# Filler matmuls on TensorE between the groups of the attention edge loop

A Trainium2 kernel in raw Bass, reviewed for correctness before it was run.

## The reference

~~~python
import numpy as np
import jax
import jax.numpy as jnp
def _softmax(x, axis=-1):
    return jax.nn.softmax(x, axis=axis)
def _gelu(x):
    return jax.nn.gelu(x, approximate=True)
def _silu(x):
    return jax.nn.silu(x)
def _sigmoid(x):
    return jax.nn.sigmoid(x)
def _layernorm(x, axis=-1, eps=1e-05):
    m = jnp.mean(x, axis=axis, keepdims=True)
    v = jnp.var(x, axis=axis, keepdims=True)
    return (x - m) / jnp.sqrt(v + eps)
def _scatter_add(tgt, idx, src, axis=0):
    return tgt.at[idx].add(src)
def _segment_sum(src, seg, n):
    return jax.ops.segment_sum(src, seg, n)
kernel_name = 'mk_gnn_resnorm_d4_gnn_r32_f4661f'
def setup_inputs(seed: int=0):
    np.random.seed(seed)
    _w = jnp.asarray
    def _rec_inputs():
        import jax
        import jax.numpy as jnp
        _gk = jax.random.key(seed)
        x = -0.0003713 + 1 * jax.random.normal(jax.random.fold_in(_gk, 1), (3125, 128), jnp.float32)
        _s = jax.random.randint(jax.random.fold_in(_gk, 2), (25000,), 0, 3125, jnp.int32)
        _d = jax.random.randint(jax.random.fold_in(_gk, 3), (25000,), 0, 3125, jnp.int32)
        _loop = jnp.arange(3125, dtype=jnp.int32)
        src = jnp.concatenate([_s, _d, _loop])
        dst = jnp.concatenate([_d, _s, _loop])
        _o = jnp.argsort(dst, stable=True)
        src = src[_o]
        dst = dst[_o]
        edge_weight = 0.000452788 + 0.999756 * jax.random.normal(jax.random.fold_in(_gk, 13), (53125,), jnp.float32)
        return (x, src, dst, edge_weight)
    x, src, dst, edge_weight = _rec_inputs()
    def _L0_gnn_setup():
        import jax, jax.numpy as jnp
        import numpy as np
        EPS = 1e-05
        key = jax.random.key(seed)
        ks = jax.random.split(key, 6)
        N, E, C, L = (3125, 50000, 128, 4)
        x = jax.random.normal(ks[0], (N, C), dtype=jnp.float32)
        edge_index = jax.random.randint(ks[1], (2, E), 0, N, dtype=jnp.int64)
        Wl = jax.random.normal(ks[2], (L, C, C), dtype=jnp.float32) * (1.0 / np.sqrt(C))
        bl = jax.random.normal(ks[3], (L, C), dtype=jnp.float32) * 0.01
        Wr = jax.random.normal(ks[4], (L, C, C), dtype=jnp.float32) * (1.0 / np.sqrt(C))
        ln_w = jnp.ones((L, C), dtype=jnp.float32)
        ln_b = jnp.zeros((L, C), dtype=jnp.float32)
        return {'x': x, 'edge_index': edge_index, 'Wl': Wl, 'bl': bl, 'Wr': Wr, 'ln_w': ln_w, 'ln_b': ln_b}
    _L0_gnn_all = _L0_gnn_setup()
    _L0_gnn_in = {k: v for k, v in _L0_gnn_all.items() if k in ('Wl', 'bl', 'Wr', 'ln_w', 'ln_b')}
    del _L0_gnn_all
    def _L1_gnn_setup():
        import jax, jax.numpy as jnp
        import numpy as np
        N_NODES = 3125
        N_EDGES = 50000
        D_IN = 128
        D_OUT = 128
        key = jax.random.key(seed)
        k1, k2, k3, k4, k5 = jax.random.split(key, 5)
        x = jax.random.normal(k1, (N_NODES, D_IN), dtype=jnp.float32)
        edge_index = jax.random.randint(k2, (2, N_EDGES), 0, N_NODES, dtype=jnp.int64)
        edge_features = jax.random.normal(k3, (N_EDGES,), dtype=jnp.float32)
        bound = 1.0 / np.sqrt(D_IN)
        W = jax.random.uniform(k4, (D_OUT, D_IN), minval=-bound, maxval=bound, dtype=jnp.float32)
        b = jax.random.uniform(k5, (D_OUT,), minval=-bound, maxval=bound, dtype=jnp.float32)
        return {'x': x, 'edge_index': edge_index, 'edge_features': edge_features, 'W': W, 'b': b}
    _L1_gnn_all = _L1_gnn_setup()
    _L1_gnn_in = {k: v for k, v in _L1_gnn_all.items() if k in ('W', 'b')}
    del _L1_gnn_all
    def _L2_gnn_setup():
        import jax, jax.numpy as jnp
        import numpy as np
        N, E, DIM, H = (50000, 25000, 128, 8)
        HD = DIM // H
        EPS = 1e-05
        def _batch_norm(x, g, b):
            mean = jnp.mean(x, axis=0)
            var = jnp.mean((x - mean) ** 2, axis=0)
            return (x - mean) * jax.lax.rsqrt(var + EPS) * g + b
        key = jax.random.key(seed)
        ks = jax.random.split(key, 12)
        s = 1.0 / np.sqrt(DIM)
        inp = {'h': jax.random.normal(ks[0], (N, DIM), jnp.float32), 'src': jax.random.randint(ks[1], (E,), 0, N, jnp.int32), 'dst': jax.random.randint(ks[2], (E,), 0, N, jnp.int32), 'Wq': jax.random.normal(ks[3], (DIM, DIM), jnp.float32) * s, 'Wk': jax.random.normal(ks[4], (DIM, DIM), jnp.float32) * s, 'Wv': jax.random.normal(ks[5], (DIM, DIM), jnp.float32) * s, 'Wo': jax.random.normal(ks[6], (DIM, DIM), jnp.float32) * s, 'bo': jnp.zeros((DIM,), jnp.float32), 'bn1_g': jnp.ones((DIM,), jnp.float32), 'bn1_b': jnp.zeros((DIM,), jnp.float32), 'bn2_g': jnp.ones((DIM,), jnp.float32), 'bn2_b': jnp.zeros((DIM,), jnp.float32), 'W1': jax.random.normal(ks[7], (DIM, 2 * DIM), jnp.float32) * s, 'b1': jnp.zeros((2 * DIM,), jnp.float32), 'W2': jax.random.normal(ks[8], (2 * DIM, DIM), jnp.float32) * (1.0 / np.sqrt(2 * DIM)), 'b2': jnp.zeros((DIM,), jnp.float32)}
        return inp
    _L2_gnn_all = _L2_gnn_setup()
    _L2_gnn_in = {k: v for k, v in _L2_gnn_all.items() if k in ('Wq', 'Wk', 'Wv', 'Wo', 'bo', 'bn1_g', 'bn1_b', 'bn2_g', 'bn2_b', 'W1', 'b1', 'W2', 'b2')}
    del _L2_gnn_all
    def _L3_gnn_setup():
        import jax, jax.numpy as jnp
        import numpy as np
        N_NODES = 3125
        D_IN = 128
        D_OUT = 128
        N_EDGES = 50000
        key = jax.random.key(seed)
        k1, k2, k3, k4 = jax.random.split(key, 4)
        x = jax.random.normal(k1, (N_NODES, D_IN), dtype=jnp.float32)
        edges = jax.random.randint(k2, (2, N_EDGES), 0, N_NODES, dtype=jnp.int32)
        bound = 1.0 / np.sqrt(D_IN)
        W = jax.random.uniform(k3, (D_OUT, D_IN), minval=-bound, maxval=bound, dtype=jnp.float32)
        b = jax.random.uniform(k4, (D_OUT,), minval=-bound, maxval=bound, dtype=jnp.float32)
        return {'x': x, 'edges': edges, 'W': W, 'b': b}
    _L3_gnn_all = _L3_gnn_setup()
    _L3_gnn_in = {k: v for k, v in _L3_gnn_all.items() if k in ('W', 'b')}
    del _L3_gnn_all
    return {'x': x, 'src': src, 'dst': dst, 'edge_weight': edge_weight, 'L0_gnn_Wl': _L0_gnn_in['Wl'], 'L0_gnn_bl': _L0_gnn_in['bl'], 'L0_gnn_Wr': _L0_gnn_in['Wr'], 'L0_gnn_ln_w': _L0_gnn_in['ln_w'], 'L0_gnn_ln_b': _L0_gnn_in['ln_b'], 'L1_gnn_W': _L1_gnn_in['W'], 'L1_gnn_b': _L1_gnn_in['b'], 'L2_gnn_Wq': _L2_gnn_in['Wq'], 'L2_gnn_Wk': _L2_gnn_in['Wk'], 'L2_gnn_Wv': _L2_gnn_in['Wv'], 'L2_gnn_Wo': _L2_gnn_in['Wo'], 'L2_gnn_bo': _L2_gnn_in['bo'], 'L2_gnn_bn1_g': _L2_gnn_in['bn1_g'], 'L2_gnn_bn1_b': _L2_gnn_in['bn1_b'], 'L2_gnn_bn2_g': _L2_gnn_in['bn2_g'], 'L2_gnn_bn2_b': _L2_gnn_in['bn2_b'], 'L2_gnn_W1': _L2_gnn_in['W1'], 'L2_gnn_b1': _L2_gnn_in['b1'], 'L2_gnn_W2': _L2_gnn_in['W2'], 'L2_gnn_b2': _L2_gnn_in['b2'], 'L3_gnn_W': _L3_gnn_in['W'], 'L3_gnn_b': _L3_gnn_in['b']}
def reference(x, src, dst, edge_weight, L0_gnn_Wl, L0_gnn_bl, L0_gnn_Wr, L0_gnn_ln_w, L0_gnn_ln_b, L1_gnn_W, L1_gnn_b, L2_gnn_Wq, L2_gnn_Wk, L2_gnn_Wv, L2_gnn_Wo, L2_gnn_bo, L2_gnn_bn1_g, L2_gnn_bn1_b, L2_gnn_bn2_g, L2_gnn_bn2_b, L2_gnn_W1, L2_gnn_b1, L2_gnn_W2, L2_gnn_b2, L3_gnn_W, L3_gnn_b):
    import jax
    import jax.numpy as jnp
    def _L0_gnn_ref(x, edge_index, Wl, bl, Wr, ln_w, ln_b):
        import jax, jax.numpy as jnp
        import numpy as np
        EPS = 1e-05
        N = x.shape[0]
        src, dst = (edge_index[0], edge_index[1])
        deg = jax.ops.segment_sum(jnp.ones_like(dst, dtype=x.dtype), dst, num_segments=N)
        inv_deg = jnp.where(deg > 0, 1.0 / deg, 0.0)[:, None]
        for l in range(Wl.shape[0]):
            agg = jax.ops.segment_sum(x[src], dst, num_segments=N) * inv_deg
            h = agg @ Wl[l].T + bl[l] + x @ Wr[l].T
            mu = jnp.mean(h, axis=-1, keepdims=True)
            var = jnp.mean(jnp.square(h - mu), axis=-1, keepdims=True)
            h = (h - mu) * jax.lax.rsqrt(var + EPS) * ln_w[l] + ln_b[l]
            x = jax.nn.relu(h)
        return x
    def _L1_gnn_ref(x, edge_index, edge_features, W, b):
        import jax, jax.numpy as jnp
        import numpy as np
        N_NODES = 3125
        N_EDGES = 50000
        D_IN = 128
        D_OUT = 128
        src, dst = (edge_index[0], edge_index[1])
        n = x.shape[0]
        messages = x[src] @ W.T + b
        out = jax.ops.segment_sum(messages, dst, num_segments=n)
        counts = jax.ops.segment_sum(jnp.ones_like(dst, dtype=messages.dtype), dst, num_segments=n)
        counts = jnp.maximum(counts, 1.0)
        out = out / counts[:, None]
        return jax.nn.relu(out)
    def _L2_gnn_ref(h, src, dst, Wq, Wk, Wv, Wo, bo, bn1_g, bn1_b, bn2_g, bn2_b, W1, b1, W2, b2):
        import jax, jax.numpy as jnp
        import numpy as np
        N, E, DIM, H = (50000, 25000, 128, 8)
        HD = DIM // H
        EPS = 1e-05
        def _batch_norm(x, g, b):
            mean = jnp.mean(x, axis=0)
            var = jnp.mean((x - mean) ** 2, axis=0)
            return (x - mean) * jax.lax.rsqrt(var + EPS) * g + b
        n = h.shape[0]
        h_in1 = h
        hn = _batch_norm(h, bn1_g, bn1_b)
        Q = (hn @ Wq).reshape(n, H, HD)
        K = (hn @ Wk).reshape(n, H, HD)
        V = (hn @ Wv).reshape(n, H, HD)
        score = jnp.einsum('ehd,ehd->eh', K[src], Q[dst]) / np.sqrt(HD)
        score = jnp.clip(score, -5.0, 5.0)
        smax = jax.ops.segment_max(score, dst, num_segments=n)
        a = jnp.exp(score - smax[dst])
        asum = jax.ops.segment_sum(a, dst, num_segments=n)
        a = a / asum[dst]
        m = V[src] * a[:, :, None]
        wV = jax.ops.segment_sum(m, dst, num_segments=n).reshape(n, DIM)
        h2 = wV @ Wo + bo
        h2 = h_in1 + h2
        h_in2 = h2
        h3 = _batch_norm(h2, bn2_g, bn2_b)
        h3 = jax.nn.relu(h3 @ W1 + b1) @ W2 + b2
        return h_in2 + h3
    def _L3_gnn_ref(x, edges, W, b):
        import jax, jax.numpy as jnp
        import numpy as np
        N_NODES = 3125
        D_IN = 128
        D_OUT = 128
        N_EDGES = 50000
        num_nodes = x.shape[0]
        src, tgt = (edges[0], edges[1])
        aggregated = jax.ops.segment_sum(x[src], tgt, num_segments=num_nodes)
        counts = jax.ops.segment_sum(jnp.ones_like(tgt, dtype=x.dtype), tgt, num_segments=num_nodes)
        counts = jnp.maximum(counts, 1.0)
        combined = x + aggregated / counts[:, None]
        out = combined @ W.T + b
        return jax.nn.relu(out)
    edge_index = jnp.stack([src, dst])
    x = _layernorm(x + _L0_gnn_ref(x, edge_index, L0_gnn_Wl, L0_gnn_bl, L0_gnn_Wr, L0_gnn_ln_w, L0_gnn_ln_b), axis=-1)
    x = _layernorm(x + _L1_gnn_ref(x, edge_index, edge_weight, L1_gnn_W, L1_gnn_b), axis=-1)
    x = _layernorm(x + _L2_gnn_ref(x, src, dst, L2_gnn_Wq, L2_gnn_Wk, L2_gnn_Wv, L2_gnn_Wo, L2_gnn_bo, L2_gnn_bn1_g, L2_gnn_bn1_b, L2_gnn_bn2_g, L2_gnn_bn2_b, L2_gnn_W1, L2_gnn_b1, L2_gnn_W2, L2_gnn_b2), axis=-1)
    x = _layernorm(x + _L3_gnn_ref(x, edge_index, L3_gnn_W, L3_gnn_b), axis=-1)
    return x
_drawn_inputs = setup_inputs
def setup_inputs(seed=0):
    import zlib
    import numpy as np
    out = dict(_drawn_inputs(seed))
    spreads = {'L0_gnn_ln_w': (1.0, 0.2),
     'L0_gnn_ln_b': (0.0, 0.1),
     'L2_gnn_bo': (0.0, 0.1),
     'L2_gnn_bn1_g': (1.0, 0.2),
     'L2_gnn_bn1_b': (0.0, 0.1),
     'L2_gnn_bn2_g': (1.0, 0.2),
     'L2_gnn_bn2_b': (0.0, 0.1),
     'L2_gnn_b1': (0.0, 0.1),
     'L2_gnn_b2': (0.0, 0.1)}
    factors = {'L0_gnn_bl': 3.876}
    for name, (base, spread) in spreads.items():
        noise = np.random.default_rng([zlib.crc32(name.encode()), seed]).standard_normal(out[name].shape)
        drawn = base * np.exp(spread * noise) if base else spread * noise
        out[name] = jnp.asarray(drawn.astype(out[name].dtype))
    for name, factor in factors.items():
        out[name] = (out[name] * factor).astype(out[name].dtype)
    return out
~~~

## The kernel before

This version passed the check below.

Parts that the change does not touch are left out, as marked.

~~~python
import numpy as np
import concourse.bass as bass
from concourse import mybir
from contextlib import ExitStack, contextmanager
fp32, fp16, bf16, i32 = mybir.dt.float32, mybir.dt.float16, mybir.dt.bfloat16, mybir.dt.int32
ALU = mybir.AluOpType
ACT = mybir.ActivationFunctionType
AX = mybir.AxisListType
N, E, C = 3125, 53125, 128
HEADS, HD = 8, 16
TILE = 125
NT = N // TILE
LANES = 128
CH = -(-E // LANES)
CHP = CH + 24
ROWS, ROWG = 104, CH // 104
NO_NODE = 4000.0
WN = 5
NW = N // WN
WKEYS = WN * NT
WCODES = WN * N
WBLK = NW // TILE
BATCH = 4
NBATCH = -(-NW // BATCH)
OHR = 3
MAGIC = 12582912.0
FAR = 16777216.0
GWN = 25
GW = N // GWN
GKEYS = GWN * NT
SA = 13
GHALF = SA * GWN
BK = 5
GSTEPS = -(-CH // BK)
BLK = 500
NBLK = N // BLK
EPS = 1e-5
GRP = 4
NG = CH // GRP
VW = C + HEADS
# ... lines 41 to 48 left out
GTILES = [group_tiles(g) for g in range(NG)]
assert max(len(ts) for ts in GTILES) <= 2
FIRST_OF = [min(g for g in range(NG) if t in GTILES[g]) for t in range(NT)]
LAST_OF = [max(g for g in range(NG) if t in GTILES[g]) for t in range(NT)]
SPILL = 15
SPRAY = (slice(0, 112), slice(112, TILE))
ALPHA_LN = 4096.0
LN_BOUND = 11.4
# ... lines 57 to 80 left out
def build(nc, x, src, dst, Wl, bl, Wr, ln_w, ln_b, W1g, b1g, Wq, Wk, Wv, Wo, bo, bn1_g, bn1_b,
          bn2_g, bn2_b, W1, b1, W2, b2, W3g, b3g, out):
    ET = mybir.EngineType
    V, S, G, T = nc.vector, nc.scalar, nc.gpsimd, nc.tensor
    dram = lambda name, shape, dt: nc.dram_tensor(name, shape, dt, kind="Internal").ap()
# ... lines 86 to 95 left out
    with ctx:
        def sb(name, shape, dt, scope=ctx):
            return scope.enter_context(nc.sbuf_tensor(name, shape, dt))
        def sem(name):
            return ctx.enter_context(nc.semaphore(name))
        ps = [ctx.enter_context(nc.psum_tensor(f"bank{i}", [128, 512], fp32)) for i in range(8)]
# ... lines 102 to 134 left out
        with s1:
# ... lines 136 to 172 left out
            WT = t("WT", [128, 10, C], fp32)
# ... lines 174 to 204 left out
            FULL = (E - N3) // LANES
            REST = E - N3 - FULL * LANES
            CONSTS = 6
            SETUP_CONSTS = 10
# ... lines 209 to 215 left out
            with nc.Block() as block:
# ... lines 217 to 260 left out
                def _(pool):
                    iota = lambda o, pat, b, cm: G.iota(o, pattern=pat, base=b, channel_multiplier=cm,
                                                        allow_small_or_imprecise_dtypes=True)
                    iota(iota_f[:, :], [[1, 128]], 0, 0).then_inc(consts_ready, 1)
                    iota(iota_p[:, :], [[0, 1]], 0, 1).then_inc(consts_ready, 1)
# ... lines 266 to 287 left out
                def _(dve):
# ... lines 289 to 333 left out
                    st.run(V.tensor_reduce(out=absmax[0:TILE, 0:1], in_=xf[:, :, :], axis=AX.XY, op=ALU.max,
                                           apply_absolute_value=True))
                    V.tensor_copy(absmax[:, 1:2], absmax[:, 0:1]).then_inc(absmax_ready, 1)
                    def select(j):
# ... lines 338 to 358 left out
                    for l in range(3):
                        st.done(V.tensor_reduce(out=bound[:, l:l + 1], in_=lnw_all[:, l, :], axis=AX.X, op=ALU.max,
                                                apply_absolute_value=True))
                        st.done(V.tensor_reduce(out=bound[:, 4 + l:5 + l], in_=lnb_all[:, l, :], axis=AX.X, op=ALU.max,
                                                apply_absolute_value=True))
                    dve.wait_ge(sel_turned, WBLK)
                    decode(slice(split, NW), ps[7][:, 0:TILE], edge_ok[:, 7:8])
# ... lines 366 to 386 left out
                def _(pe):
                    pe.wait_ge(setup_step, SETUP_CONSTS)
                    T.matmul(ps[3][0:TILE, 0:8], zeros_h[0:1, 0:TILE], zeros_h[0:1, 0:8], start=True, stop=False, skip_group_check=True)
                    for g in range(ROWG):
                        pe.wait_ge(ended_ready, g + 1)
                        for j in range(WBLK):
                            last = T.matmul(ps[3][0:TILE, j:j + 1], ended[:, g, j * TILE:(j + 1) * TILE], ones_h[0:ROWS, 0:1],
                                            start=False, stop=(g == ROWG - 1), skip_group_check=True)
                    last.then_inc(chunk0_counted, 1)
                    pe.wait_ge(src_f, 1)
# ... lines 397 to 409 left out
                    pe.wait_ge(edge_ok_ready, 1)
                    T.matmul(ps[3][:, 8:10], ones[:, :], edge_ok[:, 4:6], start=True, stop=True, skip_group_check=True
                             ).then_inc(edge_ok_summed, 1)
        counts_all = sb("counts_all", [128, NT * N + 3], fp16)
        counts = counts_all[0:TILE, 0:NT * N].rearrange("p (s d) -> p s d", s=NT)
        s2 = ExitStack()
        with s2:
# ... lines 417 to 452 left out
            PER_BLK = BLK // (BATCH * WN)
            DEG_LAG = 3
# ... lines 455 to 459 left out
            with nc.Block() as block:
# ... lines 461 to 466 left out
                def _(pool):
                    G.iota(iota_k[:, :].rearrange("p (s d) -> p s d", d=GWN), pattern=[[1, NT], [NT, GWN]], base=0,
                           channel_multiplier=0, allow_small_or_imprecise_dtypes=True).then_inc(gen_consts, 1)
                    G.iota(win_off[:, :], pattern=[[-GKEYS, GW]], base=0, channel_multiplier=0,
                           allow_small_or_imprecise_dtypes=True).then_inc(gen_consts, 1)
                @block.vector
                def _(dve):
# ... lines 474 to 516 left out
                def _(pe):
# ... lines 518 to 526 left out
                    def window(w, slot):
                        a, b = banks(slot)
                        pe.wait_ge(window_free, w + 1)
                        for o in (a, b):
                            T.matmul(o, zeros[:, :], iota_k[:, 0:o.shape[1]], start=True, stop=False, skip_group_check=True)
                        with pe.Fori(0, GSTEPS) as i:
                            n = w * GSTEPS + i
                            for k in range(BK):
                                pe.wait_ge(pair_ready, n * BK + k + 2)
                                T.matmul(a, gen_sl[:, k, 0:TILE], gen_key[:, k, 0:GHALF], start=False, stop=False,
                                         skip_group_check=True)
                                T.matmul(b, gen_sl[:, k, 0:TILE], gen_key[:, k, GHALF:GKEYS], start=False,
                                         stop=False, skip_group_check=True).then_inc(pair_free, 1)
                        for o in (a, b):
                            last = T.matmul(o[:, 0:2], zeros[:, :], iota_k[:, 0:2], start=False, stop=True, skip_group_check=True)
                        last.then_inc(window_done, 1)
                    general = not_all_hit(ET.PE)
                    with pe.If(general <= 0):
                        for n in range(NBATCH):
# ... lines 546 to 548 left out
                            for i in range(in_batch(n)):
                                last = T.matmul(ps[n % 4][0:TILE, i * WKEYS:(i + 1) * WKEYS], oh_sl[n % OHR][:, :, i],
                                                oh_key[n % OHR][:, :, i], start=True, stop=True)
                            last.then_inc(batch_done, 1)
                            for b in degree_blocks_after(n):
# ... lines 554 to 597 left out
        PER = {
# ... lines 599 to 607 left out
        KINDS = ["sage", "sage", "sage", "sage_res", "message", "final"]
        PIN = [0, 1, 0, 1, 0, 1]
        W_AGG = [0, 1, 2, 3, 8, 9]
        W_SELF = [4, 5, 6, 7, None, 9]
        SEMS = {name: sem(name) for name in PER["sage"]}
        FROM_ONE = ("agg_scaled", "y_free", "y_done", "xt_copied", "out_done")
# ... lines 614 to 648 left out
        BIAS_STEPS = 9
# ... lines 650 to 665 left out
        def layers(ls):
            sl = ExitStack()
            with sl:
# ... lines 669 to 693 left out
                LOADS = {"sage": 5, "sage_res": 5, "message": 2, "final": 3}
                loaded = lambda l: 16 * sum(LOADS[KINDS[m]] for m in ls if m <= l)
                w_S = lambda name: SEMS[name]
                with nc.Block() as block:
                    @block.tensor
                    def _(pe):
# ... lines 700 to 721 left out
                        def project(l, b, nt, p):
# ... lines 723 to 725 left out
                            if own:
                                pe.wait_ge(bias_step, BIAS_STEPS * (ls.index(l) + 1))
                                T.matmul(y_ps[p][0:TILE, 0:nt * C], ones3[:, :],
                                         bias_rows[:, 0:nt, :].rearrange("p j c -> p (j c)"), start=True, stop=False, skip_group_check=True)
                                pe.wait_ge(w_S("xt_copied"), at("xt_copied", l, b, 1))
                            pe.wait_ge(w_S("agg_scaled"), at("agg_scaled", l, b, 1))
                            for j in range(nt):
                                y = y_ps[p][0:TILE, j * C:(j + 1) * C]
                                cols = slice(j * TILE, (j + 1) * TILE)
                                if own:
                                    T.matmul(y, xt_sb[:, cols], wt[:, 1, :], start=False, stop=False, skip_group_check=True)
                                last = T.matmul(y, agg_sb[:, cols], wt[:, 0, :], start=not own, stop=True, skip_group_check=own)
                            last.then_inc(w_S("y_done"), 1)
                        def turn_out(b, nt):
# ... lines 740 to 913 left out
                    def _(sp):
# ... lines 915 to 921 left out
                        for l in ls:
# ... lines 923 to 938 left out
                            if l == 0:
                                sp.wait_ge(deg_stored, 16)
                                sp.dma_start(has_edge[:, :], deg_d.rearrange("(t p) -> p t", p=TILE), allow_slow_non_contiguous=True
                                             ).then_inc(deg_cols, 16)
                                for rows in SPRAY:
# ... lines 944 to 969 left out
        Q = carve([TILE, NT + 1, C])
# ... lines 971 to 988 left out
        with s5:
            t = lambda name, shape, dt: sb(name, shape, dt, s5)
            RING = 4
            kv = carve([LANES, RING, GRP, 2 * C])
            prod = carve([LANES, GRP, C])
            VA = [carve([LANES, GRP, VW]) for _ in range(2)]
# ... lines 995 to 997 left out
            oh32 = [shared[:, :].rearrange("p (k n) -> p k n", k=GRP), t("oh32_1", [LANES, GRP, 2 * TILE], fp32)]
            iota_n = t("iota_n", [LANES, 2 * TILE], fp16)
            ident_h = t("ident_h", [LANES, LANES], fp16)
            idx = [t("idx0", [LANES, 2], i32)]
            score = [t(f"score{i}", [LANES, GRP * HEADS], fp32) for i in range(2)]
# ... lines 1003 to 1036 left out
            with s4:
# ... lines 1038 to 1052 left out
                with nc.Block() as block:
# ... lines 1054 to 1066 left out
                    def _(pool):
                        G.iota(iota_n[:, :], pattern=[[1, 2 * TILE]], base=0, channel_multiplier=0,
                               allow_small_or_imprecise_dtypes=True)
                        G.iota(win_start[:, :], pattern=[[-TILE, NT]], base=0, channel_multiplier=0,
                               allow_small_or_imprecise_dtypes=True)
                        pool.wait_ge(counts_saved, 32)
                        G.memset(acc[:, :, :], 0.0)
                        G.memset(oh32[1][:, :, :], 0.0)
                    @block.tensor
                    def _(pe):
                        pe.wait_ge(bn_in, 80)
                        for i, (b, d0, w, t0, nt) in enumerate(order):
# ... lines 1079 to 1081 left out
                            for j in range(nt):
# ... lines 1083 to 1087 left out
                                T.matmul(kv_ps[n % 3][0:TILE, 0:2 * C], hn, wkvq[:, 0:2, :].rearrange("p w c -> p (w c)"),
                                         start=True, stop=True)
                                T.matmul(ps[5 + n % 3][0:TILE, 0:C], hn, wkvq[:, 2, :], start=True, stop=True).then_inc(qkv_done, 1)
                    @block.vector
                    def _(dve):
# ... lines 1093 to 1102 left out
                        V.memset(Q[:, NT, :], 0.0)
                        V.tensor_copy(ident_h[:, :], ident[:, :])
                        dve.wait_ge(att_in, 48)
                        st = Steps(dve, acc_step)
# ... lines 1107 to 1115 left out
                    def _(act):
                        act.wait_ge(bn_var, 1)
                        S.activation(bcol[:, 2:3], bmv[:, 1:2], ACT.Sqrt, bias=eps_t[:, 0:1]).then_inc(bn_std, 1)
                        act.wait_ge(bn_ready, 1)
                        def norm(i):
                            act.wait_ge(x2_turned, min(i, NBLK) + NBLK if i >= 2 else NBLK + 1)
                            if i >= 2:
                                act.wait_ge(qkv_done, first_tile[i - 1])
                            w = order[i][2]
                            S.activation(hn_T[i % 2][:, 0:w], ps[2 + i % 2][:, 0:w], ACT.Identity,
                                         scale=bcol[:, 4:5], bias=bcol[:, 5:6]).then_inc(hn_ready, 1)
                        norm(0)
                        for i, (b, d0, w, t0, nt) in enumerate(order):
                            if i < NBLK:
                                norm(i + 1)
                            if i >= 2:
                                act.wait_ge(kv_out_done[i % 2], 32 * (i // 2))
                            for j in range(nt):
                                n = first_tile[i] + j
                                act.wait_ge(qkv_done, n + 1)
                                S.copy(kv_out[i % 2][:, j, :], kv_ps[n % 3][0:TILE, 0:2 * C]).then_inc(kv_copied, 1)
            tile_ps = [ps[4 + i][0:TILE, 0:VW] for i in range(2)]
            a_ps = [ps[7][:, 32 * i:32 * i + 32].rearrange("p (k h) -> p k h", h=HEADS) for i in range(2)]
            def windows_spanned(engine):
                return load_registers(nc, engine, flags[0:1, 0:4], NT)[1]
            with nc.Block() as block:
                @block.sync
                def _(sp):
                    sp.dma_start(q_d.rearrange("(t p) c -> p t c", p=TILE), Q[:, 0:NT, :]).then_inc(q_out_done, 16)
                    sp.dma_start(wo[:, :], Wo).then_inc(cols_in, 16)
                    for i, col in ((0, bn2_g), (1, bn2_b), (7, bo), (8, b1[0:C]), (9, b1[C:2 * C]), (10, b2)):
                        sp.dma_start(bcol6[:, i:i + 1], column(col)).then_inc(cols_in, 16)
                    sp.wait_ge(cols_in, 16 * 7)
                    sp.wait_ge(q_out_done, 16)
                @block.gpsimd
                def _(pool):
                    wide = windows_spanned(ET.Pool)
                    def gather(out_rows, table_d, index, signal):
                        G.indirect_dma_start(out=out_rows, out_offset=None, in_=table_d,
                                             in_offset=bass.IndirectOffsetOnAxis(ap=index, axis=0)).then_inc(signal, 16)
                    with pool.If(wide <= 1):
                        for g in range(NG):
                            if g >= RING:
                                pool.wait_ge(va_ready, g - RING + 1)
                            for k in range(GRP):
                                c = g * GRP + k
                                gather(kv[:, g % RING, k, :], kv_d, srcidx[:, c:c + 1], kv_in[g % RING])
                    with pool.Else():
                        pool.wait_ge(oh_ready, 1)
                        pool.sem_inc(pool_waits, 1)
                        pool.wait_ge(q_out_done, 16)
                        pool.sem_inc(pool_waits, 1)
                        with pool.Fori(0, CH) as c:
                            pool.wait_ge(gen_added, c * NT + 1)
                            pool.sem_inc(pool_waits, 1)
                            G.tensor_copy(idx[0][:, 0:1], srcidx[:, bass.ds(c, 1)]).then_inc(gen_idx, 1)
                            G.tensor_copy(idx[0][:, 1:2], qidx[:, bass.ds(c, 1)]).then_inc(gen_idx, 1)
                            pool.wait_ge(gen_idx, c * 2 + 2)
                            pool.sem_inc(pool_waits, 1)
                            gather(kv[:, 0, 0, :], kv_d, idx[0][:, 0:1], gen_in)
                            gather(kv[:, 0, 1, 0:C], q_d, idx[0][:, 1:2], gen_in)
                @block.vector
                def _(dve):
                    wide = windows_spanned(ET.DVE)
                    iota_ps = ps[6][:, 0:2 * TILE]
                    sums_ps = [ps[6][:, 256 + 32 * i:288 + 32 * i] for i in range(2)]
                    V.tensor_copy(iota_ps, iota_n[:, :])
                    V.memset(ps[4][:, :], 0.0).then_inc(att_consts, 1)
                    dve.sem_inc(gen_added, 1)
                    dve.wait_ge(att_consts, 1)
                    def one_hots(n):
                        shape = [LANES, GRP, len(GTILES[n]) * TILE]
                        V.tensor_tensor(oh16[:, n % 4, :, 0:shape[2]], iota_ps[:, 0:shape[2]].unsqueeze(1).to_broadcast(shape),
                                        reldst[:, n * GRP:(n + 1) * GRP].unsqueeze(2).to_broadcast(shape),
                                        ALU.is_equal).then_inc(oh_ready, 1)
                    with dve.If(wide <= 1):
                        one_hots(0)
                        one_hots(1)
                        for g in range(NG):
                            r = g % RING
                            dve.wait_ge(kv_in[r], (g // RING + 1) * 16 * GRP)
                            dve.wait_ge(qe_done, g + 1)
                            if g:
                                dve.wait_ge(score_sum, g)
                            V.tensor_tensor(prod[:, :, :], kv[:, r, :, 0:C],
                                            ps[2 + g % 2][:, 0:GRP * C].rearrange("p (k c) -> p k c", k=GRP),
                                            ALU.mult).then_inc(prod_ready, 1)
                            dve.wait_ge(prod_ready, g + 1)
                            V.tensor_reduce(out=sums_ps[g % 2], in_=prod[:, :, :].rearrange("p k (h c) -> p (k h) c", h=HEADS),
                                            axis=AX.X, op=ALU.add).then_inc(score_sum, 1)
                            dve.wait_ge(score_sum, g + 1)
                            V.tensor_scalar(score[g % 2][:, :], sums_ps[g % 2], 5.0, -5.0, ALU.min, ALU.max).then_inc(score_ready, 1)
                            if g + 2 < NG:
                                one_hots(g + 2)
                            dve.wait_ge(a_ready, g + 1)
                            V.tensor_tensor(VA[g % 2][:, :, 0:C].rearrange("p k (h c) -> p k h c", h=HEADS),
                                            kv[:, r, :, C:2 * C].rearrange("p k (h c) -> p k h c", h=HEADS),
                                            a_ps[g % 2].unsqueeze(3).to_broadcast([LANES, GRP, HEADS, HD]),
                                            ALU.mult).then_inc(va_ready, 1)
                    with dve.Else():
                        dve.sem_inc(oh_ready, 1)
                        with dve.Fori(0, CH) as c:
                            dve.wait_ge(gen_in, (c + 1) * 32)
                            V.tensor_tensor(prod[:, 0, :], kv[:, 0, 0, 0:C], kv[:, 0, 1, 0:C], ALU.mult).then_inc(prod_ready, 1)
                            V.tensor_scalar(rel_all[:, :], win_start[:, :], dst_l[:, bass.ds(c, 1)], None, ALU.add)
                            dve.wait_ge(prod_ready, c + 1)
                            V.tensor_reduce(out=score[0][:, 0:HEADS], in_=prod[:, 0, :].rearrange("p (h c) -> p h c", h=HEADS),
                                            axis=AX.X, op=ALU.add).then_inc(score_sum, 1)
                            dve.wait_ge(score_sum, c + 1)
                            V.tensor_scalar(score[0][:, 0:HEADS], score[0][:, 0:HEADS], 5.0, -5.0, ALU.min, ALU.max).then_inc(gen_score, 1)
                            dve.wait_ge(gen_a, c + 1)
                            V.tensor_tensor(VA[0][:, 0, 0:C].rearrange("p (h c) -> p h c", h=HEADS),
                                            kv[:, 0, 0, C:2 * C].rearrange("p (h c) -> p h c", h=HEADS),
                                            VA[0][:, 0, C:VW].unsqueeze(2).to_broadcast([LANES, HEADS, HD]), ALU.mult)
                            with dve.Fori(0, NT) as w:
                                dve.wait_ge(gen_added, c * NT + w + 1)
                                V.tensor_scalar(oh32[0][:, 0, 0:TILE], iota_n[:, 0:TILE], rel_all[:, bass.ds(w, 1)], None,
                                                ALU.is_equal).then_inc(gen_oh, 1)
                                dve.wait_ge(gen_seg, c * NT + w + 1)
                                V.tensor_tensor(acc[:, bass.ds(w, 1), :], acc[:, bass.ds(w, 1), :],
                                                ps[4][0:TILE, 0:VW].unsqueeze(1), ALU.add).then_inc(gen_added, 1)
                @block.tensor
                def _(pe):
                    pe.wait_ge(att_consts, 1)
                    wide = windows_spanned(ET.PE)
                    def turn(n):
                        pe.wait_ge(oh_ready, n + 1)
                        if n >= 2:
                            pe.wait_ge(ohT_ready, n - 1)
                        bank = ps[n % 2][:, :].bitcast(fp16)
                        for w in range(len(GTILES[n])):
                            for k in range(GRP):
                                last = T.transpose(bank[0:TILE, (w * GRP + k) * LANES:(w * GRP + k + 1) * LANES],
                                                   oh16[:, n % 4, k, w * TILE:(w + 1) * TILE], ident_h[:, :])
                        last.then_inc(tr_done, 1)
                    def pick(n):
                        pe.wait_ge(ohT_ready, n + 1)
                        if n >= 2:
                            pe.wait_ge(prod_ready, n - 1)
                        nw = len(GTILES[n])
                        for k in range(GRP):
                            for w in range(nw):
                                last = T.matmul(ps[2 + n % 2][:, k * C:(k + 1) * C], ohT[n % 2][:, w, k, :], Q[:, GTILES[n][w], :],
                                                start=(w == 0), stop=(w == nw - 1))
                        last.then_inc(qe_done, 1)
                    def sums(n):
                        pe.wait_ge(va_ready, n + 1)
                        pe.wait_ge(oh32_ready, n + 1)
                        for w, tile in enumerate(GTILES[n]):
                            if tile >= 2 and n == FIRST_OF[tile]:
                                pe.wait_ge(tile_taken, tile - 1)
                            for k in range(GRP):
                                last = T.matmul(tile_ps[tile % 2], oh32[n % 2][:, k, w * TILE:(w + 1) * TILE], VA[n % 2][:, k, :],
                                                start=(n == FIRST_OF[tile] and k == 0), stop=(n == LAST_OF[tile] and k == GRP - 1))
                        last.then_inc(seg_done, 1)
                    with pe.If(wide <= 1):
                        for n in range(2):
                            turn(n)
                            pick(n)
                        for g in range(NG):
                            if g + 2 < NG:
                                turn(g + 2)
                            if g:
                                sums(g - 1)
                            if g + 2 < NG:
                                pick(g + 2)
                        sums(NG - 1)
                    with pe.Else():
                        with pe.Fori(0, CH) as c:
                            with pe.Fori(0, NT) as w:
                                pe.wait_ge(gen_oh, c * NT + w + 1)
                                T.matmul(ps[4][0:TILE, 0:VW], oh32[0][:, 0, 0:TILE], VA[0][:, 0, :], start=True,
                                         stop=True).then_inc(gen_seg, 1)
                @block.scalar
                def _(act):
                    wide = windows_spanned(ET.Activation)
                    def copy_turned(n):
                        act.wait_ge(tr_done, n + 1)
                        if n >= 2:
                            act.wait_ge(qe_done, n - 1)
                        nw = len(GTILES[n])
                        S.copy(ohT[n % 2][:, 0:nw, :, :].rearrange("p w k n -> p (w k n)"),
                               ps[n % 2][:, :].bitcast(fp16)[0:TILE, 0:nw * GRP * LANES]).then_inc(ohT_ready, 1)
                    def widen(n):
                        act.wait_ge(oh_ready, n + 1)
                        if n >= 2:
                            act.wait_ge(seg_done, n - 1)
                        w = len(GTILES[n]) * TILE
                        S.copy(oh32[n % 2][:, :, 0:w], oh16[:, n % 4, :, 0:w]).then_inc(oh32_ready, 1)
                    def take_tiles(n):
                        done = [tile for tile in range(NT) if LAST_OF[tile] == n]
                        for tile in done:
                            act.wait_ge(seg_done, n + 1)
                            S.copy(acc[:, tile, :], tile_ps[tile % 2]).then_inc(tile_taken, 1)
                    with act.If(wide <= 1):
                        copy_turned(0)
                        copy_turned(1)
                        widen(0)
                        for g in range(NG):
                            act.wait_ge(score_ready, g + 1)
                            if g >= 2:
                                act.wait_ge(seg_done, g - 1)
                            by_head = score[g % 2][:, :].rearrange("p (k h) -> p k h", h=HEADS)
                            S.activation(a_ps[g % 2], by_head, ACT.Exp)
                            S.activation(VA[g % 2][:, :, C:VW], by_head, ACT.Exp).then_inc(a_ready, 1)
                            if g + 2 < NG:
                                copy_turned(g + 2)
                            if g + 1 < NG:
                                widen(g + 1)
                            if g:
                                take_tiles(g - 1)
                        take_tiles(NG - 1)
                    with act.Else():
                        with act.Fori(0, CH) as c:
                            act.wait_ge(gen_score, c + 1)
                            S.activation(VA[0][:, 0, C:VW], score[0][:, 0:HEADS], ACT.Exp).then_inc(gen_a, 1)
        arena_at[0] = arena_mid
        s6 = ExitStack()
        with s6:
            t = lambda name, shape, dt: sb(name, shape, dt, s6)
            wvT = [carve([C, BLK]) for _ in range(2)]
            h2T = parts_all[0][:, :, :, :].rearrange("p t h c -> p (t h c)").bitcast(fp32)
            rden = carve([TILE, NT, HEADS])
            w1 = t("w1", [C, 2 * C], fp32)
            w2 = t("w2", [C, 2, C], fp32)
            hn = shared[:, 0:BLK]
            hid = [t(f"hid{i}", [C, 2, BLK], fp32) for i in range(2)]
            arena_at[0] = (NT - 1) * N + 16 - (NT - 1) * N % 16
            u = [carve([TILE, BLK // TILE, C]) for _ in range(2)]
            bst = t("bst6", [C, NBLK + 1, 6], fp32)
            bmv = t("bmv6", [C, 2], fp32)
            bcol = bcol6
            b2_added = sem("b2_added")
            stats = t("stats6", [TILE, 4, 6], fp32)
            mv = t("mv6", [TILE, 4, 2], fp32)
            std = t("std6", [TILE, 4], fp32)
            rstd = t("rstd6", [TILE, 4], fp32)
            ff_in = sem("ff_in")
            rden_step = sem("rden_step")
            wv_ready = sem("wv_ready")
            wvt_done = sem("wvt_done")
            wvt_copied = sem("wvt_copied")
            h2_done = sem("h2_done")
            h2_copied = sem("h2_copied")
            h2_stats = sem("h2_stats")
            bn2_step = sem("bn2_step")
            bn2_var = sem("bn2_var")
            bn2_std = sem("bn2_std")
            bn2_ready = sem("bn2_ready")
            hn2_ready = sem("hn2_ready")
            hid_done = sem("hid_done")
            hid_copied = sem("hid_copied")
            ff_done = sem("ff_done")
            u_ready = sem("u_ready")
            u_stats = sem("u_stats")
            u_std = sem("u_std")
            u_normed = sem("u_normed")
            hi_ready = sem("hi_ready")
            u_step = sem("u_step")
            with nc.Block() as block:
                @block.sync
                def _(sp):
                    sp.dma_start(w1[:, :], W1).then_inc(ff_in, 16)
                    sp.dma_start(w2[:, :, :], W2.rearrange("(j f) c -> f j c", j=2)).then_inc(ff_in, 16)
                    sp.wait_ge(h2_copied, NBLK + 1)
                    for rows in SPRAY:
                        sp.dma_start(counts_all[rows, SPILL * N:(NT - 1) * N],
                                     counts_d[rows, 0:(NT - 1 - SPILL) * N]).then_inc(counts_back, 16)
                @block.tensor
                def _(pe):
                    def turn(b, nt, t0):
                        pe.wait_ge(wv_ready, b + 1)
                        if b >= 2:
                            pe.wait_ge(wvt_copied, b - 1)
                        for j in range(nt):
                            last = T.transpose(ps[b % 2][:, j * TILE:(j + 1) * TILE], acc[:, t0 + j, 0:C], ident[0:TILE, 0:TILE])
                        last.then_inc(wvt_done, 1)
                    def hidden(b, w):
                        pe.wait_ge(hn2_ready, b + 1)
                        if b:
                            pe.wait_ge(hid_copied, b)
                        for j in range(2):
                            last = T.matmul(ps[4 + j][:, 0:w], w1[:, j * C:(j + 1) * C], hn[:, 0:w], start=True, stop=True)
                        last.then_inc(hid_done, 1)
                    every = list(blocks())
                    turn(0, 4, 0)
                    for b, d0, w, t0, nt in every:
                        if b < NBLK:
                            turn(b + 1, every[b + 1][4], every[b + 1][3])
                        pe.wait_ge(wvt_copied, b + 1)
                        if b >= 2:
                            pe.wait_ge(h2_copied, b - 1)
                        for j in range(nt):
                            o = ps[2 + b % 2][:, j * TILE:(j + 1) * TILE]
                            T.matmul(o, wo[:, :], wvT[b % 2][:, j * TILE:(j + 1) * TILE], start=True, stop=False)
                            for part in range(2):
                                last = T.matmul(o, x2[:, t0 + j, part, :], ident_a[0:TILE, 4, :], start=False, stop=(part == 1))
                        last.then_inc(h2_done, 1)
                    pe.wait_ge(ff_in, 32)
                    hidden(0, BLK)
                    for b, d0, w, t0, nt in every:
                        if b < NBLK:
                            hidden(b + 1, every[b + 1][2])
                        pe.wait_ge(hid_copied, b + 1)
                        if b >= 2:
                            pe.wait_ge(u_ready, b - 1)
                        for j in range(nt):
                            y = ps[6 + b % 2][0:TILE, j * C:(j + 1) * C]
                            cols = slice(j * TILE, (j + 1) * TILE)
                            T.matmul(y, hid[b % 2][:, 0, cols], w2[:, 0, :], start=True, stop=False)
                            T.matmul(y, hid[b % 2][:, 1, cols], w2[:, 1, :], start=False, stop=False)
                            last = T.matmul(y, h2T[:, d0 + j * TILE:d0 + (j + 1) * TILE], ident[:, :], start=False, stop=True)
                        last.then_inc(ff_done, 1)
                @block.scalar
                def _(act):
                    act.wait_ge(b2_added, 1)
                    every = list(blocks())
                    def copy_turned(b, w):
                        act.wait_ge(wvt_done, b + 1)
                        if b >= 2:
                            act.wait_ge(h2_done, b - 1)
                        S.copy(wvT[b % 2][:, 0:w], ps[b % 2][:, 0:w]).then_inc(wvt_copied, 1)
# ... lines 1438 to 1526 left out
_INS = ["x", "src", "dst", "L0_gnn_Wl", "L0_gnn_bl", "L0_gnn_Wr", "L0_gnn_ln_w", "L0_gnn_ln_b", "L1_gnn_W", "L1_gnn_b",
        "L2_gnn_Wq", "L2_gnn_Wk", "L2_gnn_Wv", "L2_gnn_Wo", "L2_gnn_bo", "L2_gnn_bn1_g", "L2_gnn_bn1_b",
        "L2_gnn_bn2_g", "L2_gnn_bn2_b", "L2_gnn_W1", "L2_gnn_b1", "L2_gnn_W2", "L2_gnn_b2", "L3_gnn_W", "L3_gnn_b"]
def kernel(**inputs):
# ... lines 1531 to 1534 left out
    for name in _INS:
        a = np.ascontiguousarray(inputs[name])
        arrays[f"in_{name}"] = a
        args.append(nc.dram_tensor(f"in_{name}", a.shape, mybir.dt.from_np(a.dtype), kind="ExternalInput").ap())
    out = nc.dram_tensor("out", (N, C), fp32, kind="ExternalOutput").ap()
# ... lines 1540 to 1542 left out
~~~

## The change

In the attention edge loop TensorE waits on the gathers and on the other engines between groups, and its clock drops when it idles. The change adds `stay_busy`, which issues eleven 250-column fp16 matmuls after each `pick(g + 2)` so the array stays warm for the real matmuls that follow. The operands are constants already in SBUF, `ident_h` and `iota_n`. The product goes to columns 64 to 313 of `ps[7]`, which nothing reads, so the results are meant to be unchanged.

~~~diff
--- before.py
+++ after.py
@@ -1267,8 +1267,11 @@
                             for k in range(GRP):
                                 last = T.matmul(tile_ps[tile % 2], oh32[n % 2][:, k, w * TILE:(w + 1) * TILE], VA[n % 2][:, k, :],
                                                 start=(n == FIRST_OF[tile] and k == 0), stop=(n == LAST_OF[tile] and k == GRP - 1))
                         last.then_inc(seg_done, 1)
+                    def stay_busy():
+                        for _ in range(11):
+                            T.matmul(ps[7][:, 64:314], ident_h[:, :], iota_n[:, 0:250], start=True, stop=True, skip_group_check=True)
                     with pe.If(wide <= 1):
                         for n in range(2):
                             turn(n)
                             pick(n)
@@ -1278,8 +1281,9 @@
                             if g:
                                 sums(g - 1)
                             if g + 2 < NG:
                                 pick(g + 2)
+                                stay_busy()
                         sums(NG - 1)
                     with pe.Else():
                         with pe.Fori(0, CH) as c:
                             with pe.Fori(0, NT) as w:
~~~

## The check

The check is the build for the chip, then a run in the instruction-level simulator with its race detector on. The run must end, and the outputs must be finite and agree with the reference within bounds. The ways it can end:

A. it passes
B. a data race: two accesses to the same memory (SBUF, PSUM or DRAM) that nothing orders, a PSUM bank conflict among them
C. a semaphore race: a wait that different increments can meet, or an increment or clear that is not ordered with a wait and can change what the wait sees
D. deadlock or hang: instructions wait on each other for ever, whether the build finds the cycle, the simulator stops, or the run times out
E. NaN or inf turns up in an output or on the way
F. wrong values: finite, but they differ from the reference by more than the check allows
G. a read of memory that was never written or still holds another tile's data, or an access out of bounds
H. the build refuses the kernel: no space, an operand or instruction that the hardware rules do not allow, or a check of the builder such as low-precision accumulation
I. the chip stops the program with an error

## The review, before the run

**Bank 7, shared with `a_ps` (least trust).** The fillers write `ps[7][:, 64:314]` on all 128 partitions. The same bank holds `a_ps = [ps[7][:, 32 * i:32 * i + 32] ...]`, columns 0 to 63. ScalarE writes it with `S.activation(a_ps[g % 2], by_head, ACT.Exp)`, and VectorE reads it in the `VA` product. No bytes overlap. The Trainium skill's PSUM page, however, says two engines must not touch one bank and 32-partition quadrant at once, even at disjoint columns. The pairs therefore have to be ordered by bank.

Order against VectorE's read in trip g:
- `stay_busy` of trip g follows `pick(g + 2)`.
- `pick(g + 2)` waits `ohT_ready >= g + 3` and `prod_ready >= g + 1`.
- The second count covers only `prod` of group g, which VectorE issues before its `VA` product of group g.
- The first comes from ScalarE's `copy_turned(g + 2)`. It follows `Exp` of group g and, through `oh_ready`, `one_hots(g + 2)`, which VectorE also issues before that product.
- Nothing makes TensorE wait for `va_ready >= g + 1` before the fillers; `sums(g)` waits for that one trip later.

Order against ScalarE's next write:
- `Exp` of group g+1 waits `score_ready >= g + 2` and `seg_done >= g`.
- `score_ready` depends on `qe_done >= g + 2`, which is `pick(g + 1)`, issued before the fillers of trip g-1.
- `seg_done >= g` is `sums(g - 1)`, issued in trip g before `pick(g + 2)`. It covers the fillers of trip g-1 and not those of trip g.
- The fillers carry no increment, so no engine could wait for them directly.

Both pairs are unordered. The window is also real. Eleven matmuls of 250 columns take about 1.2 µs warm and 2.3 µs cold. From the start of `VA` of group g to `Exp` of group g+1, VectorE does the product, `prod`, the reduction and the clamp, roughly 2 µs. In that time TensorE must finish `turn`, run `sums(g - 1)` (from trip 1 on), wait for ScalarE's copy and run the 4 to 8 fp32 matmuls of `pick` before the fillers start. The fillers can easily reach into `Exp` or the `VA` read of group g+1. Late gathers may move the timing but add no order.

**Other banks.** Before the change each bank had one producer and consumer handshake: 0 and 1 for `turn`, 2 and 3 for `pick`, 4 and 5 for `sums`, 6 for VectorE alone, and 7 for ScalarE and VectorE. The old bank 7 pair is ordered: `Exp` of g+1 needs `score_ready` from a VectorE instruction issued after `VA` of g. No bank is spare, so the fillers had to share one.

**Written bits.** `start=True` clears the bits of bank 7 and leaves the data of `a_ps` alone. No matmul accumulates there in this block, so values survive apart from a collision.

**Operands.** `ident_h` is [128, 128] fp16 and `iota_n[:, 0:250]` is its full fp16 width. Both are written in the previous block and only read here. The output ends at column 314 of 512, one bank. Values up to 249 are finite and exact.

**Counts and hangs.** NG is 416 / 4 = 104, so 102 calls make 1122 matmuls. They neither wait nor increment, so no semaphore count shifts and no new cycle arises. The wide branch is untouched.

**Later use of bank 7.** The feed-forward part writes `ps[6 + b % 2]` in a later block, after `sums(NG - 1)` on the same in-order engine. This is safe if the block's end joins the engines, as the existing reuse already assumes.

**Numerics.** Nothing reads columns 64 to 313 in this block.

What remains is whether the detector judges PSUM by bank or by bytes; by bytes the version would pass.

A 0.19, B 0.72, C 0.01, D 0.01, E 0.01, F 0.02, G 0.02, H 0.01, I 0.01

Forecast: B.

## The result

The version failed with a data race.

~~~text
PsumBankConflict: PSUM bank conflict (core 0): PE WRITE(bank7) and the earlier DVE READ(bank7) both use PSUM bank 7, partitions 0-31, and nothing orders them: the earlier instruction is DVE instruction #1180 and engine PE is only synchronized with DVE instructions through #1179. Two engines may not access one 2048-byte PSUM bank within the same 32-partition quadrant at the same time, reads included and whether or not their bytes overlap (here partitions 0-127 on DVE and 0-127 on PE): the bank is one single-ported RAM per partition and the hardware does not arbitrate. On trn2 the NEFF runs to completion and NRT reports TRAINIUM_NC_ERROR_TYPE_PSUM_COLLISION (NRT_EXEC_COMPLETED_WITH_ERR, code 1004), a colliding read can return corrupted data and a colliding Activation or DVE write is mostly dropped; measured for every pairing of a PE write, an Activation read or write and a DVE read or write in one block, clean across quadrants and across banks. Order the two with a semaphore wait, or put them on different banks. (neuron-cc's scheduler fences such pairs, in a pass concourse does not run; Tile serializes the accesses to each PSUM bank.)
Prior Instruction I-10322 : DVE TensorTensor wait:S[a_ready]>=1 out=[dt.float32@counts_all_set+34912:[[39064, 128], [136, 4], [1, 128]]] in=[dt.float32@counts_all_set+30432:[[39064, 128], [256, 4], [1, 128]], dt.float32@bank7_set:[[512, 128], [1, 32], [0, 16]]] op=AluOpType.mult  update:S[va_ready]++1
Current Instruction I-11584 :  PE Matmult out=[dt.float32@bank7_set+64:[[512, 128], [1, 250]]] in=[dt.float16@iota_n_set:[[250, 128], [1, 250]], dt.float16@ident_h_set:[[128, 128], [1, 128]]] start_tensor_calc=True stop_tensor_calc=True tile_size=(128, 128) tile_position=(0, 0) 
~~~

## The repair

A later version passed the same check. Against the failing version:

~~~diff
--- before.py
+++ after.py
@@ -1247,48 +1247,46 @@
                             for k in range(GRP):
                                 last = T.transpose(bank[0:TILE, (w * GRP + k) * LANES:(w * GRP + k + 1) * LANES],
                                                    oh16[:, n % 4, k, w * TILE:(w + 1) * TILE], ident_h[:, :])
                         last.then_inc(tr_done, 1)
                     def pick(n):
                         pe.wait_ge(ohT_ready, n + 1)
                         if n >= 2:
                             pe.wait_ge(prod_ready, n - 1)
                         nw = len(GTILES[n])
+                        for i in range(11):
+                            T.matmul(ps[2 + n % 2][:, (i % 2) * 256:(i % 2) * 256 + 250], ident_h[:, :], iota_n[:, 0:2 * TILE], start=True, stop=True)
                         for k in range(GRP):
                             for w in range(nw):
                                 last = T.matmul(ps[2 + n % 2][:, k * C:(k + 1) * C], ohT[n % 2][:, w, k, :], Q[:, GTILES[n][w], :],
                                                 start=(w == 0), stop=(w == nw - 1))
                         last.then_inc(qe_done, 1)
                     def sums(n):
                         pe.wait_ge(va_ready, n + 1)
                         pe.wait_ge(oh32_ready, n + 1)
                         for w, tile in enumerate(GTILES[n]):
                             if tile >= 2 and n == FIRST_OF[tile]:
                                 pe.wait_ge(tile_taken, tile - 1)
                             for k in range(GRP):
                                 last = T.matmul(tile_ps[tile % 2], oh32[n % 2][:, k, w * TILE:(w + 1) * TILE], VA[n % 2][:, k, :],
                                                 start=(n == FIRST_OF[tile] and k == 0), stop=(n == LAST_OF[tile] and k == GRP - 1))
                         last.then_inc(seg_done, 1)
-                    def stay_busy():
-                        for _ in range(11):
-                            T.matmul(ps[7][:, 64:314], ident_h[:, :], iota_n[:, 0:250], start=True, stop=True, skip_group_check=True)
                     with pe.If(wide <= 1):
                         for n in range(2):
                             turn(n)
                             pick(n)
                         for g in range(NG):
                             if g + 2 < NG:
                                 turn(g + 2)
                             if g:
                                 sums(g - 1)
                             if g + 2 < NG:
                                 pick(g + 2)
-                                stay_busy()
                         sums(NG - 1)
                     with pe.Else():
                         with pe.Fori(0, CH) as c:
                             with pe.Fori(0, NT) as w:
                                 pe.wait_ge(gen_oh, c * NT + w + 1)
                                 T.matmul(ps[4][0:TILE, 0:VW], oh32[0][:, 0, 0:TILE], VA[0][:, 0, :], start=True,
                                          stop=True).then_inc(gen_seg, 1)
                 @block.scalar
                 def _(act):
~~~

## Which parts matter

Each of these was run through the same check:

- only the part of the repair at lines 1256 to 1256 (from `for k in range(GRP):`) of the failing version: failed with a data race, as before
- only the part of the repair at lines 1285 to 1285 (from `stay_busy()`) of the failing version: passed the check

## Why

The faulty write is in the added `stay_busy`: `T.matmul(ps[7][:, 64:314], ident_h[:, :], iota_n[:, 0:250], ...)`. Bank 7 also holds `a_ps`, columns 0 to 63. ScalarE writes `a_ps` with `S.activation(a_ps[g % 2], by_head, ACT.Exp)`, and VectorE reads it in the `VA` product. The bytes do not overlap, but the check requires accesses to be ordered by bank and quadrant.

The printed pair can be placed in the loop. The prior instruction waits for `a_ready` at 1, and the code waits `a_ready, g + 1`, so it is the `VA` product of group 0. On TensorE, trip 0 runs `turn(2)`, no `sums`, `pick(2)`, then the fillers. The latest VectorE work that TensorE has seen by then comes from these waits:

- `turn(2)` waits `oh_ready` at 3, the increment of `one_hots(2)`.
- `pick(2)` waits `ohT_ready` at 3, from ScalarE, and `prod_ready` at 1, from an earlier VectorE instruction.

VectorE issues `one_hots(2)` just before the `VA` product of group 0. That fits the message: the product is #1180 and TensorE is synchronized only through #1179. Reading #1179 as `one_hots(2)` is inferred from code order. The write cannot be from trip 1 or later: `turn(3)` waits `oh_ready` at 4, and `one_hots(3)` follows that product.

Every later trip that calls `stay_busy` has the same gap. `sums(g - 1)` waits `va_ready` at g, which covers the product of group g-1 and not that of group g.

By the code there is a second unordered pair. `Exp` of group g+1 waits `seg_done` at g once g is at least 1. That increment comes from `sums(g - 1)`, which TensorE issues before the fillers of trip g. No tool message shows this pair, so it rests on the code alone.

The run of parts decides which line cures. Deleting only the call `stay_busy()` passed. No TensorE write to bank 7 is then left in this loop, and bank 7 goes back to its ScalarE and VectorE handshake. This removes the conflicting access and does not hide it from the check.

Adding only the fillers in `pick` still failed with a data race, so they play no part in the cure. Deleting the definition of `stay_busy` only removes code that is no longer called; that deletion alone was not run.

The fillers in `pick` keep the purpose of the change in a place that is already ordered:

- From n = 2 on they write `ps[2 + n % 2]` after `pe.wait_ge(prod_ready, n - 1)`, that is, after VectorE's read of the same bank for group n-2. For n = 0 and 1 this loop has no earlier read of the bank.
- They precede the real matmuls, whose last one increments `qe_done`, so VectorE's next read of the bank comes after them.
- The real matmuls start with `start=(w == 0)` and cover 4 × 128 = 512 columns, so every filler value is overwritten.

A wait on `va_ready` at g+1 before `stay_busy` would order the reported read. It would leave `Exp` of group g+1 free to meet the fillers (not run).

The evidence does not settle whether the fillers make the loop faster. It also does not show how often the accesses would overlap in time.

## On a chip

Yes, whenever the accesses really overlap in time. The Trainium skill's PSUM page says the bank is not arbitrated: the run ends with error 1004, colliding reads mostly return wrong data and a colliding ScalarE write is mostly dropped, which here would damage the attention weights in `a_ps`. No chip run is shown, so whether the timing brings them together is open.

## The review in hindsight

The review chose B and named the pair that the tool reported. The deciding step was to treat the bank as the unit of conflict and then ask how far along VectorE each TensorE wait reaches. It found that `ohT_ready` and `prod_ready` stop short of the `VA` product of group g, and that "`sums(g)` waits for that one trip later". That matches the printed limit of one instruction short.

It went on to check the opposite side, `Exp` of group g+1 against the fillers, which the tool did not need to report.

The estimate of about 2 µs was not needed, since the message speaks of missing order and not of measured overlap. The doubt it left open, "whether the detector judges PSUM by bank or by bytes", was settled by the message: the conflict holds "whether or not their bytes overlap". No step in the argument for B was wrong.

## What to carry to other kernels

When filler or warm-up matmuls are added, choose their PSUM target by bank and 32-partition quadrant and not by free columns, because a bank and quadrant shared with another engine needs order on both sides. Find the wait that puts the write after the other engine's last access, and the increment that puts the other engine's next access after the write. A place to look first is inside an existing handshake for the bank: after its free wait, before its real matmuls, and fully overwritten by them. Check there that the free wait covers every other engine that touches the bank, that no accumulation group is open in it, and that the real matmuls begin with `start=True`.
